# A change to a kernel

A Trainium2 kernel in Tile. Each change is traced through the code before it is run; then its result is given, and at the end why.

## The inputs

From the reference program:

~~~python
kernel_name = 'mk_conv_attn_hybrid_d2_conv_nhwc256_2e4f96'
~~~

The reference program's inputs, by name, type and shape:

~~~text
x: float32 [8, 56, 56, 256]
L0_conv_qkv_w: float32 [768, 256]
L0_conv_qkv_b: float32 [768]
L0_conv_lepe_w: float32 [256, 1, 3, 3]
L0_conv_lepe_b: float32 [256]
L0_conv_out_w: float32 [256, 256]
L0_conv_out_b: float32 [256]
L1_attn_Wq: float32 [256, 256]
L1_attn_bq: float32 [256]
L1_attn_Wk: float32 [256, 256]
L1_attn_bk: float32 [256]
L1_attn_Wv: float32 [256, 256]
L1_attn_bv: float32 [256]
L1_ffn_U_i: float32 [256, 256]
L1_ffn_V_i: float32 [256, 256]
L1_ffn_b_i: float32 [256]
L1_ffn_U_f: float32 [256, 256]
L1_ffn_V_f: float32 [256, 256]
L1_ffn_b_f: float32 [256]
L1_ffn_U_c: float32 [256, 256]
L1_ffn_V_c: float32 [256, 256]
L1_ffn_b_c: float32 [256]
L1_ffn_U_o: float32 [256, 256]
L1_ffn_V_o: float32 [256, 256]
L1_ffn_b_o: float32 [256]
~~~

## The kernel

This version passes the check below.

~~~python
from contextlib import ExitStack
import concourse.bass as bass
import concourse.tile as tile
from concourse import mybir
from concourse._compat import with_exitstack
from concourse.masks import make_identity
F32 = mybir.dt.float32
U32 = mybir.dt.uint32
AF = mybir.ActivationFunctionType
ALU = mybir.AluOpType
AX = mybir.AxisListType
PSUM = bass.MemoryType.PSUM
DRAM = bass.MemoryType.DRAM
SP = mybir.EngineType.SP
P = 128
C = 256
NWIN = 7
R = 8
W = NWIN * R
S = R * R
NREG = NWIN * NWIN
ROW = NWIN * S
N = NREG * S
HD = C // 8
TOPK = 4
KEYS = TOPK * S
ROUNDS = KEYS // 8 // 8
QB = 112
NQB = ROW // QB
NBLK = N // QB
HALO = 3
KB = QB + 2 * HALO
LINES = ROW + 2 * W
LEAD = QB + HALO
TB = 16
XB = 8
SLOTS = 4
PRIORITY = 3000
GATES = 3
J = 4
UJ = C // J
GJ = GATES * UJ
SCALE = 1.0 / 16.0
REPLACED = -3.0e38
MASKED = -1.0e30
def _rsqrt(nc, out, var, eps, mhalf):
    nc.gpsimd.tensor_scalar(out, var, eps, None, ALU.add)
    nc.gpsimd.tensor_tensor(out, out, mhalf, ALU.pow)
def _halve(nc, t, views):
    for v in views:
        for g in (0, 2):
            w = v.rearrange("p (j g u) -> p j g u", g=GATES, u=UJ)[:, :, g, :]
            nc.vector.tensor_scalar(w, w, 0.5, None, ALU.mult)
@with_exitstack
def _layers(ctx: ExitStack, tc, a, out):
    x, xt, xh = a["x"], a["xt"], a["xh"]
    nc = tc.nc
    nb = x.shape[0]
    const = ctx.enter_context(tc.tile_pool(name="const", bufs=1))
    images_p = ctx.enter_context(tc.tile_pool(name="images", bufs=nb))
    rowp = ctx.enter_context(tc.tile_pool(name="row", bufs=2))
    keep = ctx.enter_context(tc.tile_pool(name="keep", bufs=2))
    one = ctx.enter_context(tc.tile_pool(name="one", bufs=1))
    work = ctx.enter_context(tc.tile_pool(name="work", bufs=3))
    two = ctx.enter_context(tc.tile_pool(name="two", bufs=2))
    small = ctx.enter_context(tc.tile_pool(name="small", bufs=6))
    image = ctx.enter_context(tc.tile_pool(name="image", bufs=1))
    rwork = ctx.enter_context(tc.tile_pool(name="r_work", bufs=3))
    dram = ctx.enter_context(tc.tile_pool(name="dram", bufs=1, space=DRAM))
    ps_sc = ctx.enter_context(tc.tile_pool(name="ps_sc", bufs=2, space=PSUM))
    ps_pt = ctx.enter_context(tc.tile_pool(name="ps_pt", bufs=1, space=PSUM))
    ps_av = ctx.enter_context(tc.tile_pool(name="ps_av", bufs=1, space=PSUM))
    ps_mm = ctx.enter_context(tc.tile_pool(name="ps_mm", bufs=2, space=PSUM))
    ps_r = ctx.enter_context(tc.tile_pool(name="ps_r", bufs=1, space=PSUM))
    def bank():
        return ps_mm.tile([P, 512], F32, name="mm")
    ident = const.tile([P, P], F32, name="ident")
    make_identity(nc, ident)
    mhalf = const.tile([P, NQB + 1], F32, name="mhalf")
    nc.vector.memset(mhalf, -0.5)
    grp = const.tile([P, P], F32, name="grp")
    nc.gpsimd.memset(grp, 0.125)
    for mult, base, step in ((1, 0, -8), (-1, 7, 8)):
        nc.gpsimd.affine_select(
            out=grp, in_=grp, compare_op=ALU.is_ge, fill=0.0, base=base,
            pattern=[[step, P // 8], [0, 8]], channel_multiplier=mult,
        )
    mask = const.tile([QB, 3, KB], F32, name="mask")
    nc.gpsimd.memset(mask, 0.0)
    for v in range(3):
        bounds = [(-1, 0, 1), (1, 2 * HALO, -1)]
        if v == 0:
            bounds.append((0, -HALO, 1))
        if v == 2:
            bounds.append((0, KB - HALO - 1, -1))
        for mult, base, step in bounds:
            nc.gpsimd.affine_select(
                out=mask[:, v, :], in_=mask[:, v, :], compare_op=ALU.is_ge, fill=MASKED,
                base=base, pattern=[[step, KB]], channel_multiplier=mult,
            )
    def load(name, shape, src):
        t = const.tile(shape, F32, name=name)
        nc.sync.dma_start(t, src)
        return t
    w0 = load("w0", [P, 2, 3 * C], a["w0t"].rearrange("(k p) o -> p k o", p=P))
    b0 = load("b0", [P, 6], a["b0c"])
    cw = load("cw", [P, 2, 9], a["lepe_w"].rearrange("(k p) t -> p k t", p=P))
    cb = load("cb", [P, 2], a["lepe_b"])
    wo = load("wo", [P, 2, C], a["wot"].rearrange("(k p) o -> p k o", p=P))
    w1 = load("w1", [P, 2, 3 * C], a["w1t"].rearrange("(k p) o -> p k o", p=P))
    b1 = load("b1", [P, 4], a["b1c"])
    wu = load("wu", [P, 2, GATES * C], a["ut"].rearrange("(k p) o -> p k o", p=P))
    bv0 = load("bv0", [QB, C], a["bv0"].to_broadcast((QB, C)))
    bo = load("bo", [QB, C], a["bo"].to_broadcast((QB, C)))
    bv1 = load("bv1", [KB, C], a["bv1"].to_broadcast((KB, C)))
    bu = load("bu", [QB, GATES * C], a["br"].to_broadcast((QB, GATES * C)))
    _halve(nc, wu, [wu[:, k, :] for k in range(2)])
    _halve(nc, bu, [bu])
    diag = const.tile([P, 2, 9, P], F32, name="diag")
    for k in range(2):
        for t in range(9):
            nc.vector.tensor_scalar(diag[:, k, t, :], ident, cw[:, k, t : t + 1], None, ALU.mult)
    def norm_and_route(b, im):
        def chunk(p):
            xc = two.tile([P, 2, ROW], F32, name="xchunk")
            nc.sync.dma_start(
                xc, xt[b, :, p * ROW : (p + 1) * ROW].rearrange("(k q) s -> q k s", k=2)
            )
            return xc
        def stats(p):
            if p == 0:
                im["st"] = image.tile([P, 2, NWIN, 6], F32, name="gst")
                im["pool"] = image.tile([P, 2, NREG], F32, name="pool")
            xc = chunk(p)
            for k in range(2):
                nc.vector.bn_stats(im["st"][:, k, p, :], xc[:, k, :])
            nc.vector.tensor_reduce(
                im["pool"][:, :, p * NWIN : (p + 1) * NWIN],
                xc.rearrange("p k (n s) -> p k n s", s=S), AX.X, ALU.add,
            )
        def groups():
            st = im["st"]
            mv = image.tile([P, 2, 2], F32, name="gmv")
            for k in range(2):
                nc.vector.bn_aggr(mv[:, k, :], st[:, k].rearrange("p j s -> p (j s)"))
            im["gm"] = gm = images_p.tile([P, 2, 2], F32, name="gm")
            pm = bank()
            nc.tensor.matmul(pm[:, 0:2], grp, mv[:, :, 0], start=True, stop=True)
            nc.vector.tensor_copy(gm[:, 0, :], pm[:, 0:2])
            d = image.tile([P, 2], F32, name="gd")
            nc.vector.tensor_tensor(d, mv[:, :, 0], gm[:, 0, :], ALU.subtract)
            nc.vector.tensor_tensor(d, d, d, ALU.mult)
            nc.vector.tensor_tensor(d, d, mv[:, :, 1], ALU.add)
            pv = bank()
            nc.tensor.matmul(pv[:, 0:2], grp, d, start=True, stop=True)
            nc.vector.tensor_copy(gm[:, 1, :], pv[:, 0:2])
            im["rs"] = rs = images_p.tile([P, 2], F32, name="grs")
            _rsqrt(nc, rs, gm[:, 1, :], 1e-5, mhalf[:, 0:2])
        def route():
            pool = im["pool"]
            nc.vector.tensor_scalar(pool, pool, 1.0 / S, None, ALU.mult)
            normalize(im, pool)
            qk = image.tile([P, 4, NREG], F32, name="qkr")
            for m in range(4):
                pr = bank()
                for k in range(2):
                    nc.tensor.matmul(
                        pr[:, :NREG], w0[:, k, m * P : (m + 1) * P], pool[:, k, :],
                        start=(k == 0), stop=(k == 1),
                    )
                nc.scalar.activation(
                    qk[:, m, :], pr[:, :NREG], AF.Identity, bias=b0[:, m : m + 1]
                )
            pa = bank()
            for k in range(2):
                nc.tensor.matmul(
                    pa[:NREG, :NREG], qk[:, k, :], qk[:, 2 + k, :],
                    start=(k == 0), stop=(k == 1),
                )
            ar = image.tile([NREG, NREG], F32, name="ar")
            nc.vector.tensor_copy(ar, pa[:NREG, :NREG])
            top = image.tile([NREG, 8], F32, name="atop")
            im["idx"] = idx = images_p.tile([NREG, 8], U32, name="aidx")
            nc.vector.max(top, ar)
            nc.vector.max_index(idx, top, ar)
            im["kd"] = dram.tile([NREG, P, 2 * S], F32, name=f"kd{b}")
            im["vd"] = dram.tile([N, C], F32, name=f"vd{b}")
        def keys_values(p):
            xn = chunk(p)
            normalize(im, xn)
            ks = two.tile([P, NWIN, 2, S], F32, name="ks")
            for m in range(2):
                pk = bank()
                for k in range(2):
                    nc.tensor.matmul(
                        pk[:, :ROW], w0[:, k, C + m * P : C + (m + 1) * P],
                        xn[:, k, :], start=(k == 0), stop=(k == 1),
                    )
                nc.scalar.activation(
                    ks[:, :, m, :], pk[:, :ROW].rearrange("p (q s) -> p q s", s=S),
                    AF.Identity, bias=b0[:, 2 + m : 3 + m],
                )
            nc.sync.dma_start(
                im["kd"][p * NWIN : (p + 1) * NWIN].rearrange("q p s -> p q s"),
                ks.rearrange("p q k s -> p q (k s)"),
            )
            for i in range(NQB):
                pv = bank()
                for k in range(2):
                    nc.tensor.matmul(
                        pv[:QB, :C], xn[:, k, i * QB : (i + 1) * QB], w0[:, k, 2 * C :],
                        start=(k == 0), stop=(k == 1),
                    )
                vs = two.tile([QB, C], F32, name="vs")
                nc.scalar.copy(vs, pv[:QB, :C])
                nc.gpsimd.tensor_tensor(vs, vs, bv0, ALU.add)
                t0 = p * ROW + i * QB
                nc.sync.dma_start(im["vd"][t0 : t0 + QB], vs)
        return (
            [lambda p=p: stats(p) for p in range(NWIN)]
            + [groups, route]
            + [lambda p=p: keys_values(p) for p in range(NWIN)]
        )
    def normalize(im, t):
        for k in range(2):
            nc.vector.tensor_scalar(
                t[:, k, :], t[:, k, :], im["gm"][:, 0, k : k + 1], im["rs"][:, k : k + 1],
                ALU.subtract, ALU.mult,
            )
    def queries_and_lepe(b, p, im, row):
        def queries():
            row["xn"] = xn = one.tile([P, 2, LINES], F32, name="xn")
            nc.sync.dma_start(xn, xh[b, p].rearrange("(k q) s -> q k s", k=2))
            normalize(im, xn)
            row["q"] = q = rowp.tile([P, 2, ROW], F32, name="q")
            for m in range(2):
                pq = bank()
                for k in range(2):
                    nc.tensor.matmul(
                        pq[:, :ROW], w0[:, k, m * P : (m + 1) * P],
                        xn[:, k, :ROW], start=(k == 0), stop=(k == 1),
                    )
                nc.scalar.activation(
                    q[:, m, :], pq[:, :ROW], AF.Identity, bias=b0[:, m : m + 1]
                )
            row["v"] = v = rowp.tile([P, 2, R + 2, W + 2], F32, name="v")
            nc.gpsimd.memset(v[:, :, :, 0:1], 0.0)
            nc.gpsimd.memset(v[:, :, :, W + 1 :], 0.0)
            if p == 0:
                nc.gpsimd.memset(v[:, :, 0, 1 : W + 1], 0.0)
            if p == NWIN - 1:
                nc.gpsimd.memset(v[:, :, R + 1, 1 : W + 1], 0.0)
            row["sum"] = keep.tile([P, 2, R, W], F32, name="sum")
        def values(m):
            xn, v = row["xn"], row["v"]
            wv = w0[:, :, 2 * C + m * P : 2 * C + (m + 1) * P]
            bv = b0[:, 4 + m : 5 + m]
            pv = bank()
            for k in range(2):
                nc.tensor.matmul(
                    pv[:, :ROW], wv[:, k, :], xn[:, k, :ROW],
                    start=(k == 0), stop=(k == 1),
                )
            nc.scalar.activation(
                v[:, m, 1 : R + 1, 1 : W + 1].rearrange("p r (q s) -> p q r s", s=R),
                pv[:, :ROW].rearrange("p (q r s) -> p q r s", r=R, s=R),
                AF.Identity, bias=bv,
            )
            for near, lo, to in ((p - 1, ROW, 0), (p + 1, ROW + W, R + 1)):
                if not 0 <= near < NWIN:
                    continue
                ph = bank()
                for k in range(2):
                    nc.tensor.matmul(
                        ph[:, :W], wv[:, k, :], xn[:, k, lo : lo + W],
                        start=(k == 0), stop=(k == 1),
                    )
                nc.scalar.activation(v[:, m, to, 1 : W + 1], ph[:, :W], AF.Identity, bias=bv)
        def convolve(m):
            pl = bank()
            for t in range(9):
                nc.tensor.matmul(
                    pl[:, :ROW], diag[:, m, t, :],
                    row["v"][:, m, t // 3 : t // 3 + R, t % 3 : t % 3 + W],
                    start=(t == 0), stop=(t == 8),
                )
            nc.scalar.activation(
                row["sum"][:, m].rearrange("p r w -> p (r w)"), pl[:, :ROW], AF.Identity,
                bias=cb[:, m : m + 1],
            )
        return [
            queries,
            lambda: values(0),
            lambda: values(1),
            lambda: convolve(0),
            lambda: convolve(1),
        ]
    def region(n, qi, im, row):
        _, regs = nc.values_load_multi_w_load_instructions(
            im["idx"][n : n + 1, 0:TOPK], engines=[SP], min_val=0, max_val=NREG - 1,
            skip_runtime_bounds_check_because="max_index returns places in 49 columns",
        )
        kg = work.tile([P, TOPK, 2, S], F32, name="kg")
        vg = work.tile([P, 2, C], F32, name="vg")
        for j, reg in enumerate(regs):
            nc.sync.dma_start(
                kg[:, j].rearrange("p k s -> p (k s)"),
                im["kd"][bass.ds(reg, 1)].rearrange("o p s -> p (o s)"),
            )
            nc.sync.dma_start(
                vg[(j % 2) * S : (j % 2 + 1) * S, j // 2, :], im["vd"][bass.ds(reg * S, S), :]
            )
        av = ps_av.tile([P, 2, S], F32, name="av")
        for g in range(4):
            rows = slice(g * HD, (g + 1) * HD)
            sc = ps_sc.tile([P, KEYS], F32, name="sc")
            for k in range(2):
                nc.tensor.matmul(
                    sc[k * S : (k + 1) * S, :], row["q"][rows, k, qi * S : (qi + 1) * S],
                    kg[rows, :, k, :], start=True, stop=True,
                )
            top = small.tile([P, ROUNDS, 8], F32, name="top")
            left = work.tile([P, KEYS], F32, name="left")
            src = sc
            for r in range(ROUNDS):
                nc.vector.max(top[:, r, :], src)
                nc.vector.match_replace(left, top[:, r, :], src, REPLACED)
                src = left
            nmax = small.tile([P, 1], F32, name="nmax")
            nc.gpsimd.tensor_scalar(nmax, top[:, 0, 0:1], -SCALE, None, ALU.mult)
            pe = work.tile([P, KEYS], F32, name="pe")
            nc.scalar.activation(pe, sc, AF.Exp, bias=nmax, scale=SCALE)
            tot = small.tile([P, 1], F32, name="tot")
            nc.vector.scalar_tensor_tensor(
                pe, left, REPLACED, pe, ALU.is_equal, ALU.mult, accum_out=tot
            )
            inv = small.tile([P, 1], F32, name="inv")
            nc.vector.reciprocal(inv, tot)
            nc.scalar.activation(pe, pe, AF.Copy, scale=inv)
            pt = ps_pt.tile([P, 2, P], F32, name="pt")
            for jj in range(2):
                nc.tensor.transpose(pt[:, jj, :], pe[:, jj * P : (jj + 1) * P], ident)
            pts = work.tile([P, 2, P], F32, name="pts")
            nc.scalar.copy(pts, pt)
            for k in range(2):
                for jj in range(2):
                    nc.tensor.matmul(
                        av[rows, k, :], vg[:, jj, k * P + g * HD : k * P + (g + 1) * HD],
                        pts[:, jj, k * S : (k + 1) * S], start=(jj == 0), stop=(jj == 1),
                    )
        def add():
            cols = slice(qi * R, (qi + 1) * R)
            nc.vector.tensor_tensor(
                row["sum"][:, :, :, cols], av.rearrange("p k (r s) -> p k r s", s=R),
                row["sum"][:, :, :, cols], ALU.add,
            )
        return add
    def layer_norm(i, src, mv, rs):
        xl = two.tile([QB, C], F32, name="xln")
        nc.vector.tensor_scalar(
            xl, src, mv[:, i, 0:1], rs[:, i : i + 1], ALU.subtract, ALU.mult
        )
        pt = bank()
        for k in range(2):
            nc.tensor.transpose(
                pt[:, k * QB : (k + 1) * QB], xl[:, k * P : (k + 1) * P], ident[:QB, :QB]
            )
        return pt[:, : 2 * QB].rearrange("p (k t) -> p k t", t=QB)
    def project(b, p, im, row):
        def begin():
            row["x1"] = x1 = keep.tile([QB, NQB, C], F32, name="x1")
            row["xc"] = keep.tile([P, 2, LEAD + ROW + HALO], F32, name="xc")
            row["st"] = small.tile([QB, NQB, 6], F32, name="st")
            row["mv"] = small.tile([QB, NQB, 2], F32, name="mv")
            nc.sync.dma_start(
                x1, x[b, p * ROW : (p + 1) * ROW, :].rearrange("(i t) c -> t i c", t=QB)
            )
            for i in range(NQB):
                nc.gpsimd.tensor_tensor(x1[:, i, :], x1[:, i, :], bo, ALU.add)
        def block(i):
            x1, st, mv = row["x1"], row["st"], row["mv"]
            po = bank()
            for k in range(2):
                nc.tensor.matmul(
                    po[:QB, :C],
                    row["sum"][:, k].rearrange("p r w -> p (r w)")[:, i * QB : (i + 1) * QB],
                    wo[:, k, :], start=(k == 0), stop=(k == 1),
                )
            nc.vector.tensor_tensor(x1[:, i, :], po[:QB, :C], x1[:, i, :], ALU.add)
            nc.vector.bn_stats(st[:, i, :], x1[:, i, :])
            nc.vector.bn_aggr(mv[:, i, :], st[:, i, :])
        def end():
            x1, xc, mv = row["x1"], row["xc"], row["mv"]
            rs = small.tile([QB, NQB], F32, name="rs")
            _rsqrt(nc, rs, mv[:, :, 1], 1e-5, mhalf[:QB, :NQB])
            for i in range(NQB):
                nc.scalar.copy(
                    xc[:, :, LEAD + i * QB : LEAD + (i + 1) * QB],
                    layer_norm(i, x1[:, i, :], mv, rs),
                )
            if p == 0:
                nc.gpsimd.memset(xc[:, :, LEAD - HALO : LEAD], 0.0)
            else:
                nc.gpsimd.tensor_copy(xc[:, :, :LEAD], im["xl"])
            if p == NWIN - 1:
                nc.gpsimd.memset(xc[:, :, LEAD + ROW :], 0.0)
            else:
                im["xl"] = images_p.tile([P, 2, LEAD], F32, name="xl")
                nc.gpsimd.tensor_copy(im["xl"], xc[:, :, ROW : ROW + LEAD])
        return [begin] + [lambda i=i: block(i) for i in range(NQB)] + [end]
    def window_attention(b, p, im, row):
        lo = 0 if p else 1
        hi = NQB + 1 if p == NWIN - 1 else NQB
        def queries_keys():
            xc = row["xc"]
            c0, c1 = lo * QB, hi * QB + 2 * HALO
            row["q1"] = q1 = one.tile([P, 2, LEAD + ROW], F32, name="q1")
            row["k1"] = k1 = one.tile([P, 2, LEAD + ROW + HALO], F32, name="k1")
            for off, t, a0, a1 in ((0, q1, c0 + HALO, c1 - HALO), (2, k1, c0, c1)):
                for m in range(2):
                    for f in range(a0, a1, 512):
                        g = min(f + 512, a1)
                        pq = bank()
                        for k in range(2):
                            nc.tensor.matmul(
                                pq[:, : g - f], w1[:, k, (off + m) * P : (off + m + 1) * P],
                                xc[:, k, f:g], start=(k == 0), stop=(k == 1),
                            )
                        nc.scalar.activation(
                            t[:, m, f:g], pq[:, : g - f], AF.Identity,
                            bias=b1[:, off + m : off + m + 1],
                        )
            row["t2"] = one.tile([QB, NQB + 1, C], F32, name="t2")
            row["st2"] = small.tile([QB, NQB + 1, 6], F32, name="st2")
            row["mv2"] = small.tile([QB, NQB + 1, 2], F32, name="mv2")
        def block(i):
            xc, to = row["xc"], row["t2"]
            x1 = row["x1"][:, i - 1, :] if i else im["x1l"]
            n = NQB * p + i - 1
            pv = bank()
            for k in range(2):
                nc.tensor.matmul(
                    pv[:KB, :C], xc[:, k, i * QB : i * QB + KB], w1[:, k, 2 * C :],
                    start=(k == 0), stop=(k == 1),
                )
            v1 = two.tile([KB, C], F32, name="v1")
            nc.scalar.copy(v1, pv[:KB, :C])
            nc.gpsimd.tensor_tensor(v1, v1, bv1, ALU.add)
            ps = bank()
            for k in range(2):
                nc.tensor.matmul(
                    ps[:QB, :KB], row["q1"][:, k, HALO + i * QB : HALO + (i + 1) * QB],
                    row["k1"][:, k, i * QB : i * QB + KB], start=(k == 0), stop=(k == 1),
                )
            s1 = two.tile([QB, KB], F32, name="s1")
            nc.vector.scalar_tensor_tensor(
                s1, ps[:QB, :KB], SCALE, mask[:, 0 if n == 0 else 2 if n == NBLK - 1 else 1, :],
                ALU.mult, ALU.add,
            )
            nmax = small.tile([QB, 1], F32, name="nmax1")
            nc.vector.tensor_reduce(nmax, s1, AX.X, ALU.max, negate=True)
            tot = small.tile([QB, 1], F32, name="tot1")
            nc.scalar.activation(s1, s1, AF.Exp, bias=nmax, accum_out=tot)
            inv = small.tile([QB, 1], F32, name="inv1")
            nc.vector.reciprocal(inv, tot)
            pt = bank()
            nc.tensor.transpose(pt[:KB, :QB], s1, ident[:QB, :QB])
            p1 = two.tile([KB, QB], F32, name="p1")
            nc.scalar.copy(p1, pt[:KB, :QB])
            po = bank()
            nc.tensor.matmul(po[:QB, :C], p1, v1, start=True, stop=True)
            nc.vector.scalar_tensor_tensor(
                to[:, i, :], po[:QB, :C], inv, x1, ALU.mult, ALU.add
            )
            nc.vector.bn_stats(row["st2"][:, i, :], to[:, i, :])
            nc.vector.bn_aggr(row["mv2"][:, i, :], row["st2"][:, i, :])
        def begin_gates():
            row["rs2"] = small.tile([QB, NQB + 1], F32, name="rs2")
            _rsqrt(
                nc, row["rs2"][:, lo:hi], row["mv2"][:, lo:hi, 1], 1e-5, mhalf[:QB, lo:hi]
            )
            for i in range(lo, hi):
                n = NQB * p + i - 1
                nc.sync.dma_start(t2[n][:, b, :], row["t2"][:, i, :])
            if p < NWIN - 1:
                im["x1l"] = images_p.tile([QB, C], F32, name="x1l")
                nc.gpsimd.tensor_copy(im["x1l"], row["x1"][:, NQB - 1, :])
        def gates(i):
            xl = two.tile([P, 2, QB], F32, name="xlT")
            nc.scalar.copy(xl, layer_norm(i, row["t2"][:, i, :], row["mv2"], row["rs2"]))
            gs = two.tile([QB, GATES * C], F32, name="gs")
            for f, g in ((0, 2 * C), (2 * C, 3 * C)):
                pg = bank()
                for k in range(2):
                    nc.tensor.matmul(
                        pg[:QB, : g - f], xl[:, k, :], wu[:, k, f:g],
                        start=(k == 0), stop=(k == 1),
                    )
                nc.scalar.copy(gs[:, f:g], pg[:QB, : g - f])
            nc.gpsimd.tensor_tensor(gs, gs, bu, ALU.add)
            nc.sync.dma_start(
                xg[NQB * p + i - 1][:, b].rearrange("j t g -> t j g"),
                gs.rearrange("t (j g) -> t j g", g=GJ),
            )
        return (
            [queries_keys]
            + [lambda i=i: block(i) for i in range(lo, hi)]
            + [begin_gates]
            + [lambda i=i: gates(i) for i in range(lo, hi)]
        )
    t2 = [dram.tile([QB, nb, C], F32, name=f"t2d{n}") for n in range(NBLK)]
    xg = [dram.tile([J, nb, QB, GJ], F32, name=f"xgd{n}") for n in range(NBLK)]
    V = load("r_v", [P, 2, GATES * C], a["vt"].rearrange("k p m -> p k m"))
    _halve(nc, V, [V[:, k, :] for k in range(2)])
    nc.vector.tensor_scalar(V, V, 0.5, None, ALU.mult)
    state = {
        "h": const.tile([P, 2, 1, nb], F32, name="r_h0"),
        "hc": const.tile([P, 2, nb], F32, name="r_hc0"),
    }
    for t in state.values():
        nc.vector.memset(t, 0.0)
    state["h"] = state["h"][:, :, 0, :]
    gins = [const.tile([P, XB, GJ], F32, name=f"r_gin{i}") for i in range(2)]
    for t in gins:
        nc.gpsimd.memset(t, 0.0)
    pics = ps_r.tile([P, SLOTS, 2 * UJ], F32, name="r_pic")
    pos = ps_r.tile([P, SLOTS, UJ], F32, name="r_po")
    for t in (pics, pos):
        t = t.rearrange("p s u -> p (s u)")
        nc.tensor.matmul(
            t, gins[0].rearrange("p t g -> p (t g)")[:, :P], wu[:, 0, : t.shape[1]],
            start=True, stop=True, skip_group_check=True,
        )
    made = {"tokens": 0, "loaded": 0, "pic": 0, "po": 0}
    def load_terms(end):
        while made["loaded"] < min(end, made["tokens"]):
            t = made["loaded"]
            n, lo = divmod(t, QB)
            for j in range(J):
                nc.sync.dma_start(
                    gins[t // XB % 2][32 * j : 32 * j + nb], xg[n][j, :, lo : lo + XB, :]
                )
            made["loaded"] += XB
    def place_terms(end, name):
        to, f, w = {"pic": (pics, 0, 2 * UJ), "po": (pos, 2 * UJ, UJ)}[name]
        while made[name] < min(end, made["loaded"]):
            t = made[name]
            gin, s = gins[t // XB % 2], t % SLOTS
            nc.scalar.copy(to[:, s : s + 2, :], gin[:, t % XB : t % XB + 2, f : f + w])
            made[name] += 2
    def compact(t):
        return t.rearrange("p (c x) -> p c x", x=32)[:, :, :nb]
    def recurrence(blk):
        n, lo = divmod(blk * TB, QB)
        own = {}
        def begin():
            own["res"] = res = rwork.tile([P, C], F32, name="r_res", bufs=2)
            own["hs"] = rwork.tile([P, 2, TB, nb], F32, name="r_hs", bufs=2)
            nc.sync.dma_start(res, t2[n][lo : lo + TB].rearrange("t b g -> (t b) g"))
        def step(t):
            hs, h, hc = own["hs"], state["h"], state["hc"]
            at = blk * TB + t
            load_terms(at // XB * XB + 2 * XB)
            for name in ("pic", "po"):
                place_terms(at + 1, name)
            pic, po = pics[:, at % SLOTS, :], pos[:, at % SLOTS, :]
            for to, f, w in ((pic, 0, 2 * UJ), (po, 2 * UJ, UJ)):
                for k in range(2):
                    for j in range(J):
                        nc.tensor.matmul(
                            to[32 * j : 32 * j + nb, :], h[:, k, :],
                            V[:, k, j * GJ + f : j * GJ + f + w],
                            start=False, stop=(k == 1), skip_group_check=True,
                        )
            place_terms(at + 3, "pic")
            tic = rwork.tile([P, 2 * UJ], F32, name="r_tic")
            nc.vector.transpose(tic, pic)
            ig = rwork.tile([P, 4, nb], F32, name="r_ig")
            nc.scalar.activation(ig, compact(tic), AF.Tanh)
            to_ = rwork.tile([P, UJ], F32, name="r_to")
            nc.vector.transpose(to_, po)
            og = rwork.tile([P, 2, nb], F32, name="r_og")
            nc.scalar.activation(og, compact(to_), AF.Tanh)
            m = rwork.tile([P, 2, nb], F32, name="r_m")
            nc.vector.scalar_tensor_tensor(
                m, ig[:, 0:2, :], 1.0, ig[:, 2:4, :], ALU.add, ALU.mult
            )
            c = rwork.tile([P, 2, nb], F32, name="r_c")
            nc.vector.scalar_tensor_tensor(c, hc, 0.5, m, ALU.mult, ALU.add)
            tch = rwork.tile([P, 2, nb], F32, name="r_tc")
            nc.scalar.activation(tch, c, AF.Tanh, scale=0.5)
            place_terms(at + 3, "po")
            hn = hs[:, :, t, :]
            nc.vector.scalar_tensor_tensor(hn, og, 1.0, tch, ALU.add, ALU.mult)
            state["h"] = hn
            state["hc"] = hc = rwork.tile([P, 2, nb], F32, name="r_hc")
            nc.gpsimd.tensor_tensor(hc, hn, c, ALU.mult)
        def end():
            hs, res = own["hs"], own["res"]
            pt = bank()[:, : 2 * P].rearrange("p (k q) -> p k q", k=2)
            r = res.rearrange("p (j k u) -> p k j u", j=J, k=2)
            for k in range(2):
                nc.tensor.transpose(
                    pt[:, k, :], hs[:, k].rearrange("p t b -> p (t b)"), ident
                )
            for k in range(2):
                nc.vector.scalar_tensor_tensor(
                    r[:, k], pt[:, k, :].rearrange("p (j u) -> p j u", j=J), 0.5, r[:, k],
                    ALU.mult, ALU.add,
                )
            nc.sync.dma_start(
                out[:, blk * TB : (blk + 1) * TB, :].rearrange("b t c -> t b c"), res
            )
        return [begin] + [lambda t=t: step(t) for t in range(TB)] + [end]
    rows = [(b, p) for p in range(NWIN) for b in range(nb)]
    images = [{} for _ in range(nb)]
    state_of = [{} for _ in rows]
    def after(g):
        b, p = rows[g]
        im, row = images[b], state_of[g]
        return project(b, p, im, row) + window_attention(b, p, im, row)
    steps = []
    ready = 0
    def advance(n):
        with tc.high_priority(offset=PRIORITY):
            for s in steps[:n]:
                s()
        del steps[:n]
    norm = norm_and_route(0, images[0])
    for s in norm + queries_and_lepe(0, 0, images[0], state_of[0]):
        s()
    add = None
    for g, (b, p) in enumerate(rows):
        todo = after(g - 1) if g else []
        if p == 0 and b + 1 < nb:
            todo += norm_and_route(b + 1, images[b + 1])
        if g + 1 < len(rows):
            nb_, np_ = rows[g + 1]
            todo += queries_and_lepe(nb_, np_, images[nb_], state_of[g + 1])
        if p and b == 1:
            blocks = (NQB * p - 1) * QB // TB
            for k in range(ready, blocks):
                steps += recurrence(k)
            ready = blocks
            made["tokens"] = (NQB * p - 1) * QB
            rate = -(-len(steps) // (NWIN * nb))
        for qi in range(NWIN):
            done = region(p * NWIN + qi, qi, images[b], state_of[g])
            if add is not None:
                add()
            add = done
            n = -(-len(todo) // (NWIN - qi))
            for s in todo[:n]:
                s()
            todo = todo[n:]
            if steps:
                advance(rate)
    add()
    for s in after(len(rows) - 1):
        s()
    made["tokens"] = N
    for k in range(ready, N // TB):
        steps += recurrence(k)
    advance(len(steps))
def _body(tc, a, out):
    _layers(tc, a, out)
def _layout(i):
    import numpy as np
    i = {k: np.asarray(v) for k, v in i.items()}
    x = i["x"]
    b = x.shape[0]
    regions = x.reshape(b, NWIN, R, NWIN, R, C).transpose(0, 5, 1, 3, 2, 4)
    u, v, bg = (
        np.stack([np.atleast_2d(i[f"L1_ffn_{n}_{g}"]) for g in "ico"], 1) for n in "UVb"
    )
    u, v, bg = (
        w.reshape(-1, GATES, J, UJ).transpose(0, 2, 1, 3).reshape(-1, GATES * C)
        for w in (u, v, bg)
    )
    v = v.reshape(J, 2, 32, GATES * C).transpose(1, 0, 2, 3).reshape(2, P, GATES * C)
    cm = x.transpose(0, 3, 1, 2)
    xh = np.zeros((b, NWIN, C, LINES), np.float32)
    xh[..., :ROW] = regions.reshape(b, C, NWIN, ROW).transpose(0, 2, 1, 3)
    for p in range(NWIN):
        if p:
            xh[:, p, :, ROW : ROW + W] = cm[:, :, p * R - 1, :]
        if p < NWIN - 1:
            xh[:, p, :, ROW + W :] = cm[:, :, (p + 1) * R, :]
    a = {
        "xt": regions.reshape(b, C, N),
        "xh": xh,
        "x": x.reshape(b, N, C),
        "w0t": i["L0_conv_qkv_w"].T,
        "b0c": i["L0_conv_qkv_b"].reshape(6, P).T,
        "bv0": i["L0_conv_qkv_b"][None, 2 * C :],
        "lepe_w": i["L0_conv_lepe_w"].reshape(C, 9),
        "lepe_b": i["L0_conv_lepe_b"].reshape(2, P).T,
        "wot": i["L0_conv_out_w"].T,
        "bo": i["L0_conv_out_b"][None],
        "w1t": np.concatenate([i["L1_attn_W" + n].T for n in "qkv"], 1),
        "b1c": np.concatenate([i["L1_attn_bq"], i["L1_attn_bk"]]).reshape(4, P).T,
        "bv1": i["L1_attn_bv"][None],
        "ut": u,
        "vt": v,
        "br": bg,
    }
    return {k: np.ascontiguousarray(v) for k, v in a.items()}
def kernel(**inputs):
    import concourse.bacc as bacc
    from concourse.bass_utils import run_bass_kernel_spmd
    arrays = _layout(inputs)
    nc = bacc.Bacc("TRN2", target_bir_lowering=False, num_devices=1)
    aps = {
        n: nc.dram_tensor(n, v.shape, mybir.dt.from_np(v.dtype), kind="ExternalInput").ap()
        for n, v in arrays.items()
    }
    out = nc.dram_tensor("out", arrays["x"].shape, F32, kind="ExternalOutput").ap()
    with tile.TileContext(nc) as tc:
        _body(tc, aps, out)
    r = run_bass_kernel_spmd(nc, [arrays], core_ids=[0])
    return r.results[0]["out"].reshape(inputs["x"].shape)
~~~

## The check

Each version is built for the chip and then run in the instruction-level simulator with its race detector on. The run must end, and the outputs must be finite and agree with the reference within bounds. A version can fail by a data race, a semaphore race, a deadlock, NaN or inf, wrong values, a read of memory that it has not written, or a refusal by the build. The simulator fills memory that was never written with NaN and refuses most reads of bytes that still belong to an earlier tile. Tile gives a tile its slot at its first write; tiles of one tag take their slots in the order in which the code first writes them, while other ready work may be reordered; a deadlock over slots is found when the kernel is built. The race detector takes semaphore waits and drains, with what follows from them, as order. Queue order serves between TensorE's matmuls and transposes, except in the row-tile case below; on another engine it does not order a compute instruction's write after an earlier compute instruction's read, whatever the distance. It also counts as data races, when nothing orders them, two engines on one PSUM bank and 32-partition quadrant, reads included; two matmuls from different row tiles of one tiling mode into one bank and quadrant; and two Pool instructions in which different Q7 cores both read or both write the same 16 partitions, the cores being counted from each operand's start partition. A wait on an engine's compute instruction covers its earlier compute instructions. Most reads of SBUF or PSUM bytes last written under another tensor's name are refused, padding included.

## Change 1, to the kernel above

~~~diff
--- before.py
+++ after.py
@@ -572,7 +572,6 @@
                             V[:, k, j * GJ + f : j * GJ + f + w],
                             start=False, stop=(k == 1), skip_group_check=True,
                         )
-            place_terms(at + 3, "pic")
             tic = rwork.tile([P, 2 * UJ], F32, name="r_tic")
             nc.vector.transpose(tic, pic)
             ig = rwork.tile([P, 4, nb], F32, name="r_ig")
@@ -581,6 +580,7 @@
             nc.vector.transpose(to_, po)
             og = rwork.tile([P, 2, nb], F32, name="r_og")
             nc.scalar.activation(og, compact(to_), AF.Tanh)
+            place_terms(at + 3, "pic")
             m = rwork.tile([P, 2, nb], F32, name="r_m")
             nc.vector.scalar_tensor_tensor(
                 m, ig[:, 0:2, :], 1.0, ig[:, 2:4, :], ALU.add, ALU.mult
@@ -646,16 +646,13 @@
             rate = -(-len(steps) // (NWIN * nb))
         for qi in range(NWIN):
             done = region(p * NWIN + qi, qi, images[b], state_of[g])
-            if add is not None:
-                add()
-            add = done
+            done()
             n = -(-len(todo) // (NWIN - qi))
             for s in todo[:n]:
                 s()
             todo = todo[n:]
             if steps:
                 advance(rate)
-    add()
     for s in after(len(rows) - 1):
         s()
     made["tokens"] = N
@@ -663,7 +660,8 @@
         steps += recurrence(k)
     advance(len(steps))
 def _body(tc, a, out):
-    _layers(tc, a, out)
+    with tc.manual_schedule():
+        _layers(tc, a, out)
 def _layout(i):
     import numpy as np
     i = {k: np.asarray(v) for k, v in i.items()}
~~~

### Trace

1. The diff, in order.
 - In `step`, `place_terms(at + 3, "pic")` moves from before `tic` to after the `og` tanh. It touches bank `r_pic` (4 slots of 128 fp32), `gins` and `made["pic"]`.
 - In the row loop, `add()` of the previous region becomes `done()` of the current one. It touches `av` (`ps_av`, bufs=1) and `row["sum"]`.
 - The trailing `add()` goes.
 - `_body` wraps everything in `tc.manual_schedule()`, whose body is not printed. Its name suggests that instructions keep the written order; both that and scheduler reordering need to hold below.

2. Does the moved copy overwrite a slot still needed? At `at`=0, `place_terms(1)` fills slots 0,1 and the moved call with end 3 fills 2,3. At `at`=1, end 4 does nothing. At `at`=2, end 5 places tokens 4,5 in slots 0,1, while `pic` is slot 2 and tokens 0,1 were transposed in steps 0 and 1. At `at`=3 nothing is placed. The slot being read is never the slot written.

3. Could the next step find its terms missing? At `at`=2, `place_terms(at+1)` needs 3 and `made` is already 4. The matmuls of a step add onto terms that are placed in code before them, so the later position stays within the step.

4. Could the copy read a reloaded `gins` half? At `at`=8, `load_terms(24)` refills `gins[0]` with tokens 16 to 23. Tokens 8,9 were placed at `at`=6 (end 9), so every read of tokens 0 to 7 precedes that load in code. At the resume `at`=336 (p=1 gives 3*112), tokens 320 to 335 are all placed, 336%4=0 and 336/8=42 picks `gins[0]`. The sequence is continuous.

5. Same bank, two engines: the ACT copy into `r_pic` beside `nc.vector.transpose(tic, pic)`. The Trainium skill says a PSUM bank and quadrant must not be used by two engines at once. Both accesses are of one Tile tensor, and Tile serializes same-bank pairs of engines within a tensor, so the wait is generated. ACT writes leave the accumulate bits alone, as the skill states; the start=True matmuls over 512 and 256 columns set them, so adding onto copied terms still works.

6. `done()`: is `sum` ready? For row 0, `convolve` runs before the loop; for row g+1 it is in the todo of iteration g, emptied at qi=6 because n=ceil(len/1). `project` of row g runs in iteration g+1, after all seven adds. Removing the trailing `add()` loses nothing, since the last region's `done()` has run.

7. Does written order leave a slot held by a later reader? With the old delayed add, region n+1 would write the single `av` before region n's add was written; now the add comes first.
 - `mm` (2): every lambda consumes its bank itself, `layer_norm`'s result included. `sc`, `pt`: read within each g.
 - `sum` (2): `convolve` of g+1 follows `project` of g-1 in `todo`. `q` (2): g+1 takes the slot of g-1, finished one iteration earlier.
 - `xn`, `q1`, `k1`, `t2` (1): each row's list ends before the next row's starts.
 - `xl`, `x1l` (8): read in `end` or `block(0)` before the same image's next tile is written.
 - `r_hs` (2): block k+1 reads block k; k+2 is written after. `r_hc` (3): one step of life.
 None is held by a later line.

8. Could recurrence read DRAM before it is written in code? At (b=1,p), tokens stop at n<4p-1. Row p-1 writes n up to 4(p-1)+3-1=4p-2, and its last image is handled in iteration (0,p), before (1,p). At p=1 that is n=0..2. The final call follows the last `after`. Every producer precedes its reader.

9. Row tiles: only `sc` uses K=32 operands, both of one g in one row tile; reuse of the bank at g+2 waits for that bank's ACT and DVE readers. The scores order is unaltered. PSUM is 2+1+1+2+1+1=8 banks, as before.

10. Forecast: with every dependency and slot reuse pointing backwards in the text, in-order engines have no cycle. The riskiest access is the next region's first write of the single `av`, closed by `done()` directly after `region`. The residue is the unprinted behaviour of `manual_schedule` together with `high_priority`. A pass is expected.

Verdict before the run: it passes the check (chance of passing: 86 in 100).

### Result

The version passed the check.

## Why change 1 passed

A near version deadlocked:

~~~text
DeadlockException: Deadlock detected!
Tile xchunk_1016 (needed by I-1017, InstDMACopy from kernel.py::126) is waiting for a slot of tag 'xchunk' (without tag= or offset=, a tile's tag is its name) of pool 'two' (bufs=2); all of that tag's slots are held by xchunk_1006, xchunk_1011.
Tile av_880 (needed by I-908, InstMatmult from kernel.py::347) is waiting for a slot of tag 'av' (without tag= or offset=, a tile's tag is its name) of pool 'ps_av' (bufs=1); all of that tag's slots are held by av_719.
If the tiles on a line above must be live at the same time, raise bufs= for their tag or give some of them another tag.
  line 719, in kernel: with tile.TileContext(nc) as tc:
~~~

From that version to this one:

~~~diff
--- before.py
+++ after.py
@@ -647,7 +647,5 @@
         for qi in range(NWIN):
             done = region(p * NWIN + qi, qi, images[b], state_of[g])
-            if add is not None:
-                add()
-            add = done
+            done()
             n = -(-len(todo) // (NWIN - qi))
             for s in todo[:n]:
@@ -656,5 +654,4 @@
             if steps:
                 advance(rate)
-    add()
     for s in after(len(rows) - 1):
         s()
~~~

The place that could most easily break is the single `av` slot (`ps_av`, `bufs=1`) once `with tc.manual_schedule():` wraps `_layers`. `region` writes `av` with its matmuls, and only the returned `add` reads it. In this version `done()` stands directly after `region(...)`, so the last reader of one `av` is written before the first write of the next.

The near version kept `if add is not None: add()` after the next `region(...)`. There the next region's matmul into `av` is written before the add that frees the slot. The message shows it: `av_880`, needed by the InstMatmult I-908, waits while `av_719` holds the only slot. If manual scheduling keeps the written order, the add behind that matmul can never be reached. The body of `manual_schedule` is not printed, so that reading is likely rather than shown; the differing lines are only the add's position.

The `xchunk` line is likely a consequence: the DMA waits for slots whose readers, `bn_stats` and `tensor_reduce` on VectorE, are written after VectorE work that needs matmuls behind the stuck one. This version passes with the `xchunk` code unchanged.

The passing kernel before the change had the same delayed add, but no `manual_schedule`; there the scheduler could place the ready add ahead of the waiting matmul.

On a chip. No chip run of this version is shown, and a pass in the simulator leaves that open.

The trace in hindsight. The forecast was right. Steps 7 and 10 decided it: `av` has one slot, and "now the add comes first" names exactly what the near version lacks.

Step 9 holds: the 32-row slice `rows` also sets the output partitions of the `av` matmuls, but their K is 128, so only `sc` uses K=32 operands; with `bufs=2` its bank is reused at g+2. No step of the trace was found false.

The recounted numbers hold: tokens 336 at p=1, 336%4=0, 8 PSUM banks. The result settles the doubt in steps 1 and 10 about the unprinted `manual_schedule` for this program only.

To carry over. When a kernel is put under a manual schedule, check for each single-slot tag that the last reader of one tile is written before the first write of the next; a delayed consumer that a reordering scheduler tolerated can deadlock the build.
